# A change to a kernel

A Trainium2 kernel in raw Bass. Each change is traced through the code before it is run; then its result is given, and at the end why.

## The inputs

From the reference program:

~~~python
kernel_name = 'mk_prb_d1_jaxref_r8_b5fa3d'
~~~

The reference program's inputs, by name, type and shape:

~~~text
L0_attn_x: float32 [16, 256, 256]
L0_attn_gamma: float32 [256]
L0_attn_beta: float32 [256]
L0_attn_W1: float32 [128, 256]
L0_attn_b1: float32 [128]
L0_attn_W2: float32 [64, 128]
L0_attn_b2: float32 [64]
L0_attn_W3: float32 [1, 64]
L0_attn_b3: float32 [1]
L0_attn_Wqkv: float32 [192, 256]
L0_attn_bqkv: float32 [192]
L0_attn_Wout: float32 [256, 64]
L0_attn_bout: float32 [256]
L0_ffn_router: float32 [256, 8]
L0_ffn_w_up_gate: float32 [8, 256, 352]
L0_ffn_w_down: float32 [8, 176, 256]
L0_ffn_shared_w_up_gate: float32 [256, 1408]
L0_ffn_shared_w_down: float32 [704, 256]
~~~

## The kernel

This version passes the check below. Parts that the changes do not touch are left out, as marked.

~~~python
import concourse.bass as bass
from concourse import mybir
from contextlib import ExitStack
def lsn_attention_moe_block(
    nc: bass.Bass,
    x_d: bass.AP,
    gamma_d: bass.AP,
    beta_d: bass.AP,
    w1t_d: bass.AP,
    b1_d: bass.AP,
    w2t_d: bass.AP,
    b2_d: bass.AP,
# ... lines 13 to 24 left out
):
# ... lines 26 to 31 left out
    ds = bass.ds
    P = 128
    NB, S, D = x_d.shape
    DC = D // P
    NT = NB * S // P
    HALVES = S // P
    F1, G2 = w2t_d.shape
    KD = woutt_d.shape[0]
    HEADS, HD = 32, KD // 32
    TOPK = max(1, int(S * 0.1))
    ROUNDS = (TOPK + 7) // 8
    EPS = 1e-5
    SCALE = float(HD) ** -0.5
    E = router_d.shape[1]
    TOKENS = NB * S
    CAP = -(-TOKENS * 2 * 5 // (E * 4))
    SLOTS = E * CAP
    I = wdn_d.shape[1]
    TAIL = 64
    IM = I - TAIL
    J = swdn_d.shape[0]
    JC = (J - TAIL) // P
# ... lines 54 to 56 left out
    STEPS = P // STEP_ROWS
    BSTEPS = HALVES * STEPS
    R1 = 4
    R2 = 4
    NPE = CAP // P
    GPE = NPE // 2
    GB = 2 * GPE
# ... lines 64 to 69 stand in the diff
    slot_dram = nc.dram_tensor("slot_inputs", (SLOTS, D), f32, kind="Internal").ap()
    yslot_dram = nc.dram_tensor("slot_outputs", (SLOTS, D), f32, kind="Internal").ap()
    ctx = ExitStack()
    with ctx:
        def sb(name, shape, dt=f32):
            return ctx.enter_context(nc.sbuf_tensor(name, shape, dt))
        def sem(name):
            return ctx.enter_context(nc.semaphore(name))
        xn1 = sb("xn1", [P, NT, D])
        xT1 = sb("xT1", [P, DC, TOKENS])
# ... lines 80 to 93 left out
        earlier = sb("earlier", [P, P])
# ... lines 95 to 104 left out
        def halves(name, n, *dims):
            pair = []
            for half in ("high", "low"):
                pair.append(nc.alloc_sbuf_tensor_at(f"{name}_{half}", [P, *dims], f32r, offset=arena_at + 4 * taken[0]))
                part(n)
            return pair
# ... lines 111 to 176 left out
        assert taken[0] <= attn_base + 2 * TOPK * 2 * KD
        taken[0] = 0
        xe = [part(2 * D, 2) for _ in range(GPE)]
        wug = part(DC * 2 * I, DC)
        wdn = part(2 * D, 2)
        wug_r, wdn_r = [], []
        for i in range(2):
            wug_r.append(halves(f"wug{i}", DC * 2 * I, DC, 2 * I))
# ... lines 185 to 191 stand in the diff
        experts_end = taken[0]
        swug = part(DC * 2 * J, DC)
        swdn = part((JC + 1) * D, JC + 1)
        assert taken[0] <= attn_base
        taken[0] = attn_base
        swug_r = halves("swug", DC * 2 * J, DC, 2 * J)
        swdn_r = halves("swdn", (JC + 1) * D, JC + 1, D)
        xT_r = halves("xT", DC * 512, DC, 512)
# ... lines 200 to 210 left out
        ps = ctx.enter_context(nc.psum_tensor("ps", [P, 8, 512], f32))
# ... lines 212 to 214 left out
        ps_qkv = ps[:, 3, :].rearrange("p (h n) -> p h n", h=HALVES)
        ps_logit = ps[:, 4, 0:HALVES * E].rearrange("p (h n) -> p h n", h=HALVES)
        ps_before = ps[:, 7, 0:NT * E].rearrange("p (t e) -> p t e", e=E)
        ps_count = ps[:, 7, NT * E:2 * NT * E].rearrange("p (t e) -> p t e", e=E)
        PS2 = 3
        def ps_l2(s):
            return ps[:, 2 * (s % PS2):2 * (s % PS2) + 2, :]
        def ps2_before(s):
            if s >= PS2:
                return s - PS2
# ... lines 225 to 231 stand in the diff
            return ps[0:IM, 2 * (g % 2) + 1, 0:256]
        def ps_tail(g):
            return ps[:, 2 * (g % 2), 256:512]
        def ps_down(g):
            return ps[:, 4 + g % 2, :].rearrange("p (n d) -> p n d", n=2)
        consts_loaded = sem("consts_loaded")
        x_loaded = sem("x_loaded")
# ... lines 239 to 262 left out
        r1_dve = sem("r1_dve")
        r1_act = sem("r1_act")
        l2_done = sem("l2_done")
        r2_done = sem("r2_done")
        l3_done = sem("l3_done")
        batch_copied = sem("batch_copied")
# ... lines 269 to 271 left out
        gathered = [sem(f"gathered{h}") for h in range(HALVES)]
        attn_step = sem("attn_step")
        exp_ready = sem("exp_ready")
        xe_loaded = [sem(f"xe_loaded{i}") for i in range(GPE)]
        we_loaded = sem("we_loaded")
        we_high = sem("we_high")
        we_low = sem("we_low")
        xt_done = sem("xt_done")
        xt_high = sem("xt_high")
        xt_low = sem("xt_low")
        gu_done = sem("gu_done")
        silu_done = sem("silu_done")
        mul_done = sem("mul_done")
        h_high = sem("h_high")
        h_low = sem("h_low")
        down_done = sem("down_done")
        down_copied = sem("down_copied")
        y_stored = [sem(f"y_stored{i}") for i in range(2)]
        pads_zeroed = sem("pads_zeroed")
# ... lines 291 to 317 left out
        FOLDS = (12, 6, 3, 2, 1)
        SUBBED, PV_DONE = 4, 5
        AS = PV_DONE + len(FOLDS) + 2
# ... lines 321 to 323 left out
        CS = 3 * CT
        GROUPS = BSTEPS // 2
        def dve_rows(s):
            return (6, 6, 5, 4, 4, 5, 5, 5, 4, 5, 4, 6, 4, 4, 4, 4)[s % STEPS]
        passed = {name: sem(f"{name}_passed") for name in ("dve", "pe", "pool")}
# ... lines 329 to 338 stand in the diff
                (wdn[0:IM, 0, :], *(h[0:IM, 0, :] for h in wdn_r[i])),
                (wdn[TAIL:2 * TAIL, 1, :], *(h[TAIL:2 * TAIL, 1, :] for h in wdn_r[i])))]
        def expert_activations(g):
            return [(rows, sge[g % 2][rows, m, :], *(h[rows, m, :] for h in hTe_r[g % 2]))
                    for m, rows in enumerate((slice(0, IM), slice(TAIL, 2 * TAIL)))]
        block = ctx.enter_context(nc.Block())
        @block.sync
        def _(sp):
            def load_x(b):
                sp.dma_start(xn1[:, ds(b * HALVES, HALVES), :], x_t[:, ds(b * HALVES, HALVES), :]).then_inc(x_loaded, 16)
# ... lines 349 to 351 left out
            for dst, src in (
# ... lines 353 to 355 left out
                *((to[:, c:c + 1], src[c * P:(c + 1) * P].rearrange("(p o) -> p o", o=1))
                  for to, src in ((gamma, gamma_d), (beta, beta_d)) for c in range(DC)),
# ... lines 358 to 361 left out
                (b2[G2:2 * G2, :], b2_d.rearrange("(p o) -> p o", o=1)),
                (b3[:, :], b3_d.partition_broadcast(P)),
                (bout[:, :], bout_d.partition_broadcast(P)),
            ):
                sp.dma_start(dst, src).then_inc(consts_loaded, 16)
# ... lines 367 to 374 stand in the diff
            zv = slot_dram.rearrange("(k p n) d -> p k (n d)", k=NB, p=P)
            def store_batch(b):
                sp.dma_start(zv[:, ds(b, 1), :].rearrange("p k n -> p (k n)"), zeros).then_inc(slots_zeroed, 16)
# ... lines 378 to 388 stand in the diff
            def stage(b):
                sp.dma_start(xstage[:, :, :], xn1[:, ds(b * HALVES, HALVES), :]).then_inc(staged, 16)
                sp.dma_start(istage[:, :], slot_put[:, ds(b * (HALVES * 2), HALVES * 2)]).then_inc(staged, 16)
            stage(0)
# ... lines 393 to 438 stand in the diff
                sp.dma_start(resid, x_t[:, ds(c * CT, CT), :]).then_inc(resid_loaded, 16)
            load_resid(0)
            with sp.Fori(0, NCH - 1) as c:
                load_resid(c + 1)
                sp.dma_start(out_t[:, ds(c * CT, CT), :], fin).then_inc(out_stored, 16)
# ... lines 444 to 447 left out
        def _(pool):
# ... lines 449 to 477 left out
            def pace(b, op):
                if op % EVERY == 0:
                    wait_alone(pool, "pool", l2_done, b * BSTEPS + (BSTEPS + GATHER_AT + op * BSTEPS // ROW))
            def scatter_batch(b, before=None):
                wait_alone(pool, "pool", staged, b * 32 + 32)
                for h in range(HALVES):
                    for k in range(2):
                        if before is not None:
                            pace(before, TOPK + 2 * h + k)
                        pool.indirect_dma_start(
                            out=slot_dram, out_offset=bass.IndirectOffsetOnAxis(ap=istage[:, 2 * h + k:2 * h + k + 1], axis=0),
                            in_=xstage[:, h, :], in_offset=None, bounds_check=SLOTS - 1, oob_is_err=False).then_inc(scattered, 16)
            def gather_tile(b, h, first, paced):
                t = b * HALVES + h
                wait_alone(pool, "pool", idx_ready, t + 1)
                if not first:
                    wait_alone(pool, "pool", attn_step, (t - 2) * AS + PV_DONE)
# ... lines 495 to 503 stand in the diff
            LAST_PACED = [TOPK, (BSTEPS - GATHER_AT) * ROW // BSTEPS - (ROW - TOPK)]
            for b in range(EARLY):
                scatter_batch(b)
            for h in range(HALVES):
                gather_tile(0, h, True, TOPK)
            with pool.Fori(1, NB - EARLY + 1) as b:
                gather_tile(b, 0, False, TOPK)
                scatter_batch(b + (EARLY - 1), b)
# ... lines 512 to 529 stand in the diff
                split([(swug[:, c, :], swug_r[0][:, c, :], swug_r[1][:, c, :])], shared_high, shared_split, 2 * c)
                half = slice(c * ((JC + 1) // 2), (c + 1) * ((JC + 1) // 2))
                split([(swdn[:, half, :], swdn_r[0][:, half, :], swdn_r[1][:, half, :])], shared_high, shared_split, 2 * c + 1)
            with pool.Fori(0, NCH) as c:
                pool.wait_ge(sgu_done, START + c * (JC + 1))
                nc.gpsimd.tensor_copy(xT_r[0][:, :, :], xT1[:, :, ds(c * (CT * P), CT * P)]).then_inc(xT_split, 1)
                wait_alone(pool, "pool", xT_split, c * 2 + 1)
                nc.gpsimd.tensor_tensor(xT_r[1][:, :, :], xT1[:, :, ds(c * (CT * P), CT * P)], xT_r[0][:, :, :].bitcast(f32),
                                        ALU.subtract).then_inc(xT_split, 1)
                pool.wait_ge(down_done, GB * (E // 2))
                pool.wait_ge(y_stored[0], 16 * GB // 2 * (E // 2))
                pool.wait_ge(y_stored[1], 16 * GB // 2 * (E // 2))
                pool.wait_ge(comb_step, START + c * CS)
                pool.wait_ge(aoT_done, START + c)
                nc.gpsimd.tensor_copy(aos, qao[:, ds(c * CT, CT), :]).then_inc(ao_fetched, 1)
                nc.gpsimd.tensor_copy(ysidx[:, :, :], slot_get[:, ds(c * CT, CT), :]).then_inc(ysidx_ready, 1)
# ... lines 546 to 552 left out
                nc.gpsimd.tensor_tensor(resid, resid, xn1[:, ds(c * CT, CT), :], ALU.add).then_inc(resid_ready, 1)
# ... lines 554 to 557 left out
        def _(pe):
            pe.wait_ge(consts_loaded, CONSTS)
            pe.wait_ge(made, MADE)
            def transpose_first(b):
                pe.wait_ge(ln_step[0], START + b * LN[0] + (LN[0] - 1))
                pe.wait_ge(xT1_kept, START + b)
                for h in range(HALVES):
                    for c in range(DC):
                        last = nc.tensor.transpose(ps_t1[:, c, h * P:(h + 1) * P], xn1s[:, h, c * P:(c + 1) * P], ident[:, :])
                last.then_inc(t1_ready, 1)
            def router_logits(b):
                pe.wait_ge(xT1s_ready, START + b + 1)
                pe.wait_ge(logits_saved, START + b)
                for h in range(HALVES):
                    for c in range(DC):
                        last = nc.tensor.matmul(ps_logit[:, h, :], xT1s[:, c, h * P:(h + 1) * P], router[:, c, :],
                                                start=(c == 0), stop=(c == DC - 1))
                last.then_inc(logits_ready, 1)
            def transpose_second(b):
                pe.wait_ge(ln_step[1], START + b * LN[1] + LN[1])
                pe.wait_ge(xn2T_ready, START + b * DC)
                for h in range(HALVES):
                    for c in range(DC):
                        last = nc.tensor.transpose(ps_t2[:, c, h * P:(h + 1) * P], xn2s[:, h, c * P:(c + 1) * P], ident[:, :])
                last.then_inc(t2_ready, 1)
            def project(b):
                pe.wait_ge(xn2T_ready, START + b * DC + DC)
                pe.wait_ge(h_saved, START + b * 2)
                for c in range(DC):
                    last = nc.tensor.matmul(ps_h, w1t[:, c, :], xn2T[:, c, :], start=(c == 0), stop=(c == DC - 1))
                last.then_inc(h_ready, 1)
                pe.wait_ge(qkv_saved, START + b * 2)
                for h in range(HALVES):
                    for c in range(DC):
                        last = nc.tensor.matmul(ps_qkv[:, h, 0:3 * KD], xn2T[:, c, h * P:(h + 1) * P], wqkvt[:, c, :],
                                                start=(c == 0), stop=(c == DC - 1))
                last.then_inc(qkv_ready, 1)
# ... lines 595 to 605 left out
            def count_choices():
# ... lines 607 to 609 left out
                nc.tensor.matmul(ps[:, 7, NT * E:2 * NT * E], ones[:, :], hv, start=True, stop=True).then_inc(counts_ready, 1)
            def layer2(b, s, first):
                pe.wait_ge(r1_dve, b * BSTEPS + (s + 1))
                pe.wait_ge(r1_act, b * BSTEPS + (s + 1))
                if not (first and s < PS2):
                    pe.wait_ge(r2_done, b * BSTEPS + (ps2_before(s) + 1))
                for u in range(2):
                    for v in range(2):
                        last = nc.tensor.matmul(ps_l2(s)[v * G2:(v + 1) * G2, u, :], w2t[:, :],
                                                r1[:, s % R1, 4 * u + 2 * v:4 * u + 2 * v + 2, :], start=True, stop=True)
                last.then_inc(l2_done, 1)
            def layer3(steps, s):
                pe.wait_ge(r2_done, steps)
                q = s // 2
                at = 32 - 2 * q
                for c in range(4):
                    last = nc.tensor.matmul(ps[32 * c:32 * c + 32, 6, :], w3win[:, at:at + 32],
                                            r2[:, (s - 1 + c // 2) % R2, 512 * (c % 2):512 * (c % 2) + 512],
                                            start=(q == 0), stop=(q == GROUPS - 1))
                last.then_inc(l3_done, 1)
            def pair_batch(b, first):
                for s in range(BSTEPS):
# ... lines 632 to 636 left out
                    if s == 1 and not first:
                        layer3(b * BSTEPS, BSTEPS - 1)
                    elif s % 2 == 1 and s > 1:
                        if s == 3 and not first:
                            pe.wait_ge(sim_taken, b * HALVES)
                        layer3(b * BSTEPS + (s - 1), s - 2)
# ... lines 643 to 701 stand in the diff
                pe.wait_ge(xT_split, c * 2 + 2)
                for m in range(JC + 1):
                    if m == JC:
                        pe.wait_ge(ao_fetched, c + 1)
                        wait_alone(pe, "pe", aoT_low, START + c)
                        for n in range(CT):
                            last = nc.tensor.transpose(ps[0:KD, 4, n * P:(n + 1) * P], aos[:, n, :], ident[:, :])
                        last.then_inc(aoT_done, 1)
                    if 2 <= m < JC:
                        pe.wait_ge(smul_done, c * (JC + 1) + (m - 1))
                    for bank, at in ((2 * (m % 2), m * P), (2 * (m % 2) + 1, (JC + m) * P)) if m < JC else ((5, 2 * JC * P),):
                        for k in range(DC):
                            last = products(ps[:, bank, :], [w[:, k, at:at + P] for w in swug_r], [x[:, k, :] for x in xT_r],
                                            k == 0, k == DC - 1)
                    last.then_inc(sgu_done, 1)
                def down(n, ms):
                    for m in ms:
                        last = products(ps[:, 6 + n // 2, (n % 2) * D:(n % 2 + 1) * D], [h[:, m, n * P:(n + 1) * P] for h in hTs_r],
                                        [w[:, m, :] for w in swdn_r], m == 0, m == JC)
                    if m == JC:
                        last.then_inc(sdown_done, 1)
# ... lines 723 to 738 left out
        def _(act):
            act.wait_ge(consts_loaded, CONSTS)
            def keep_first(b):
                act.wait_ge(ln_step[0], START + b * LN[0] + (LN[0] - 1))
                nc.scalar.activation(xn1[:, ds(b * HALVES, HALVES), :], xn1s, ACT.Copy).then_inc(ln_step[0], 1)
                act.wait_ge(t1_ready, START + b + 1)
                act.wait_ge(logits_ready, START + b)
                nc.scalar.activation(xT1s, ps_t1, ACT.Copy).then_inc(xT1s_ready, 1)
                nc.scalar.activation(xT1[:, :, ds(b * S, S)], ps_t1, ACT.Copy).then_inc(xT1_kept, 1)
            def keep_second(b):
# ... lines 749 to 754 left out
                nc.scalar.activation(hneg[:, ds(b * S, S)], ps_h, ACT.Copy, scale=-1.0).then_inc(h_saved, 1)
                nc.scalar.activation(hb[:, ds(b * S, S)], ps_h, ACT.Identity, bias=b1[:, 0:1]).then_inc(h_saved, 1)
# ... lines 757 to 764 left out
            def relu1(b, s, first):
                if not (first and s < R1):
                    act.wait_ge(l2_done, b * BSTEPS + (s - R1 + 1))
                if s == 0:
                    act.wait_ge(batch_copied, b * 2 + 2)
                for k in range(dve_rows(s), STEP_ROWS):
                    at = step_rows(s)[k]
                    last = nc.scalar.activation(r1[:, s % R1, k, :], hneg_now, ACT.Relu, bias=hb_now[:, at:at + 1])
                last.then_inc(r1_act, 1)
            def relu2(steps, s, wait_group):
                act.wait_ge(l2_done, steps)
# ... lines 776 to 778 left out
                if wait_group is not None:
                    act.wait_ge(l3_done, wait_group)
                nc.scalar.activation(r2[:, s % R2, :].rearrange("p (u n) -> p u n", u=2), ps_l2(s), ACT.Relu, bias=b2[:, 0:1]).then_inc(r2_done, 1)
            def exp_scores(t):
                act.wait_ge(attn_step, t * AS + SUBBED)
                nc.scalar.activation(pve[:, :, KD:KD + HEADS], sc, ACT.Exp, scale=SCALE).then_inc(exp_ready, 1)
            def pair_batch(b, done):
                first = done == 0
                for s in range(BSTEPS):
# ... lines 788 to 793 left out
                    if not (first and back < 0):
                        relu2(b * BSTEPS + (back + 1), back % BSTEPS,
                              None if first and back < R2 else b * (BSTEPS // 2) + (back // 2 - 1))
                    if s % STEPS == EXP_AT and done > 1:
                        exp_scores(b * HALVES + (h - 4))
            pair_batch(0, 0)
            pair_batch(1, 1)
            with act.Fori(2, NB) as b:
# ... lines 802 to 856 stand in the diff
                    rows = slice(0, P) if m < JC else slice(KD, KD + TAIL)
                    act.wait_ge(smul_done, c * (JC + 1) + (m + 1))
                    nc.scalar.activation(hTs_r[0][rows, m, :], sgs[m % 2][rows], ACT.Copy).then_inc(shigh_done, 1)
                act.wait_ge(sdown_done, START + c * CT)
                for m in range(JC + 1):
                    if m == JC:
                        act.wait_ge(aoT_done, START + c + 1)
                        nc.scalar.activation(hTs_r[0][0:KD, JC, :], ps[0:KD, 4, :], ACT.Copy).then_inc(aoT_high, 1)
# ... lines 865 to 867 left out
                    if m < JC:
                        nc.scalar.activation(sgs[m % 2], ps[:, 2 * (m % 2), :], ACT.Silu).then_inc(ssilu_done, 1)
                    else:
                        nc.scalar.activation(sgs[m % 2][KD:KD + TAIL], ps[0:TAIL, 5, :], ACT.Silu).then_inc(ssilu_done, 1)
# ... lines 872 to 875 left out
        def _(dve):
# ... lines 877 to 892 left out
            def normalize(b, r):
                dve.wait_ge(rstd_ready[r], b + 1)
                dve.wait_ge(t2_ready if r else t1_ready, START + b)
                for h in range(HALVES):
                    nc.vector.tensor_scalar((xn2s if r else xn1s)[:, h, :], tokens(b, h), mv[:, r, h, 0:1],
                                            rstd[:, r, h:h + 1], ALU.subtract, ALU.mult).then_inc(ln_step[r], 1)
            def save_logits(b):
                dve.wait_ge(logits_ready, START + b + 1)
                nc.vector.tensor_copy(logits[:, ds(b * HALVES, HALVES), :], ps_logit).then_inc(logits_saved, 1)
# ... lines 902 to 909 left out
            dve.wait_ge(x_loaded, 16)
            statistics((0, 0))
            normalize(0, 0)
            def both_layernorms(b):
                dve.wait_ge(x_loaded, b * 16 + 32)
# ... lines 915 to 985 left out
            def copy_batch(b, first):
                if not first:
                    dve.wait_ge(r1_dve, b * BSTEPS)
                    dve.wait_ge(r1_act, b * BSTEPS)
                nc.vector.tensor_copy(hneg_now, hneg[:, ds(b * S, S)]).then_inc(batch_copied, 1)
                nc.vector.tensor_copy(hb_now, hb[:, ds(b * S, S)]).then_inc(batch_copied, 1)
                dve.wait_ge(batch_copied, b * 2 + 2)
            def relu1_begin(b, s, first):
                if not (first and s < R1):
                    dve.wait_ge(l2_done, b * BSTEPS + (s - R1 + 1))
            def relu1_row(s, k):
                at = step_rows(s)[k]
                row = nc.vector.tensor_scalar(r1[:, s % R1, k, :], hneg_now, hb_now[:, at:at + 1], 0.0, ALU.add, ALU.max)
                if k == dve_rows(s) - 1:
                    row.then_inc(r1_dve, 1)
            def zs(h):
                return [z_late if h else z0, z1, z0, z1]
            def take_sims(b):
                dve.wait_ge(l3_done, b * GROUPS + GROUPS)
                for h, z in enumerate((z0, z_late)):
                    nc.vector.scalar_tensor_tensor(z, ps_sim[:, h, :], b3[:, 0:1], off_diag[:, h, :], ALU.add, ALU.mult)\
                        .then_inc(sim_taken, 1)
            def topk_max(t, h, r):
                if r == 0:
                    wait_alone(dve, "dve", sim_taken, t + 1)
                else:
                    wait_alone(dve, "dve", topk_step, t * TS + 3 * r)
                nc.vector.max(top8[:, r, :], zs(h)[r]).then_inc(topk_step, 1)
            def topk_find(t, h, r):
                wait_alone(dve, "dve", topk_step, t * TS + (3 * r + 1))
                if r < ROUNDS - 1:
                    nc.vector.match_replace(zs(h)[r + 1], top8[:, r, :], zs(h)[r], LOWEST).then_inc(topk_step, 1)
                nc.vector.max_index(idx8[:, r, :], top8[:, r, :], zs(h)[r]).then_inc(topk_step, 1)
            def topk_rows(t, h, b):
                dve.wait_ge(topk_step, t * TS + TS)
                nc.vector.tensor_scalar(gidx[:, h, :], idx8[:, :, :].rearrange("p r k -> p (r k)"), batch_row[:, ds(b, 1)], None, ALU.add)\
                    .then_inc(idx_ready, 1)
            def weigh(t, h, n, first=False):
                if not first:
                    dve.wait_ge(attn_step, t * AS)
                dve.wait_ge(gathered[h], n * (16 * TOPK))
# ... lines 1027 to 1046 left out
            def fold(t, i):
                n = FOLDS[i]
                rows = TOPK - sum(FOLDS[:i])
                dve.wait_ge(attn_step, t * AS + (PV_DONE + i))
                nc.vector.tensor_tensor(pve[:, 0:n, :], pve[:, 0:n, :], pve[:, rows - n:rows, :], ALU.add).then_inc(attn_step, 1)
# ... lines 1052 to 1110 left out
                                scale(summed)
            pair_batch(0, 0)
            pair_batch(1, 1)
            with dve.Fori(2, NB) as b:
                pair_batch(b, 2)
            def weights_low(e):
# ... lines 1117 to 1190 stand in the diff
                    dve.wait_ge(shigh_done, c * (JC + 1) + (m + 1))
                    nc.vector.tensor_tensor(hTs_r[1][rows, m, :], sgs[m % 2][rows], hTs_r[0][rows, m, :].bitcast(f32), ALU.subtract)\
                        .then_inc(slow_done, 1)
                dve.wait_ge(sdown_done, START + c * CT)
                for m in range(JC + 1):
                    if m == JC:
                        dve.wait_ge(aoT_high, c + 1)
                        nc.vector.tensor_tensor(hTs_r[1][0:KD, JC, :], ps[0:KD, 4, :], hTs_r[0][0:KD, JC, :].bitcast(f32), ALU.subtract)\
                            .then_inc(aoT_low, 1)
                    dve.wait_ge(ssilu_done, c * (JC + 1) + (m + 1))
                    rows, bank = (slice(0, P), 2 * (m % 2) + 1) if m < JC else (slice(KD, KD + TAIL), 5)
# ... lines 1202 to 1253 left out
~~~

## The check

Each version is built for the chip and then run in the instruction-level simulator with its race detector on. The run must end, and the outputs must be finite and agree with the reference within bounds. A version can fail by a data race, a semaphore race, a deadlock, NaN or inf, wrong values, a read of memory that it has not written, or a refusal by the build. The simulator fills memory that was never written with NaN and refuses most reads of bytes that still belong to an earlier tile.

## Change 1, to the kernel above

~~~diff
--- before.py
+++ after.py
@@ -64,6 +64,7 @@
     CT = 4
     NCH = NT // CT
     BEHIND = 2
+    AHEAD = 2
     x_t = x_d.rearrange("b (h p) d -> p (b h) d", p=P)
     out_t = out_d.rearrange("b (h p) d -> p (b h) d", p=P)
     kv_dram = nc.dram_tensor("kv_rows", (TOKENS, 2 * KD), f32, kind="Internal").ap()
@@ -185,7 +186,7 @@
             wdn_r.append(halves(f"wdn{i}", 2 * D, 2, D))
             if i == 0:
                 assert taken[0] <= 2 * TOKENS
-        xTe_r = [halves(f"xTe{i}", DC * 256, DC, 256) for i in range(2)]
+        xTe_r = [halves(f"xTe{i}", DC * 256, DC, 256) for i in range(AHEAD + 1)]
         sge = [part(2 * 256, 2) for _ in range(2)]
         hTe_r = [halves(f"hTe{i}", 2 * 256, 2, 256) for i in range(2)]
         oute = [part(2 * D, 2) for _ in range(2)]
@@ -225,7 +226,8 @@
             return max(x for x in range(BSTEPS) if x % PS2 == s) - BSTEPS
         ps_sim = ps[:, 6, :].rearrange("p (h n) -> p h n", h=HALVES)
         def ps_xt(g):
-            return ps[:, 6 + g % 2, :].rearrange("p (c n) -> p c n", c=DC)
+            bank = (7, 4)[g] if g < 2 else 6 + g % 2
+            return ps[:, bank, :].rearrange("p (c n) -> p c n", c=DC)
         def ps_gate(g):
             return ps[0:IM, 2 * (g % 2), 0:256]
         def ps_up(g):
@@ -329,10 +331,12 @@
         def wait_alone(eng, name, what, value):
             eng.wait_ge(what, value)
             eng.sem_inc(passed[name], 1)
-        WEIGHTS_AT = {(0, 2): 1, (0, 8): 2, (1, 3): 3, (1, 8): 4, (2, 3): 5}
-        PEELED = 3
+        HIGH_AT = {2: 1, 7: 2, 12: 3, 17: 4, 22: 5}
+        LOW_AT = {3: 1, 8: 2, 13: 3, 18: 4, 23: 5}
+        ON_POOL = (0, 6, 7)
+        ALL = GB * (E // 2)
         EXP_AT = 0
-        EXP_GROUP = {(0, 8): NT - 3, (1, 6): NT - 2, (2, 5): NT - 1}
+        EXP_GROUP = {11: NT - 3, 22: NT - 2, 31: NT - 1}
         def expert_weights(i):
             return [(w, high, low) for w, high, low in (
                 (wug, *(h[:, :, :] for h in wug_r[i])),
@@ -367,8 +371,8 @@
             sp.wait_ge(made, 1)
             sp.dma_start(w3win[0:G2, 32:33], w3_d.rearrange("o g -> g o")).then_inc(consts_loaded, 16)
             sp.dma_start(w3win[G2:2 * G2, 33:34], w3_d.rearrange("o g -> g o")).then_inc(consts_loaded, 16)
-            AHEAD = 4
-            for b in range(1, AHEAD):
+            LOADS = 4
+            for b in range(1, LOADS):
                 sp.wait_ge(x_loaded, 16 * b)
                 load_x(b)
             sp.wait_ge(made, 2)
@@ -378,11 +382,11 @@
                 sp.wait_ge(qkv_saved, START + b * 2 + 2)
                 sp.dma_start(kv_dram[ds(b * S, S), :].rearrange("(h p) n -> p h n", p=P), kvs)\
                   .then_inc(kv_stored, 16)
-            with sp.Fori(0, NB - AHEAD) as b:
-                sp.wait_ge(x_loaded, b * 16 + 16 * AHEAD)
-                load_x(b + AHEAD)
+            with sp.Fori(0, NB - LOADS) as b:
+                sp.wait_ge(x_loaded, b * 16 + 16 * LOADS)
+                load_x(b + LOADS)
                 store_batch(b)
-            with sp.Fori(NB - AHEAD, NB) as b:
+            with sp.Fori(NB - LOADS, NB) as b:
                 store_batch(b)
             sp.wait_ge(route_done, 1)
             sp.wait_ge(ln_step[0], START + NB * LN[0])
@@ -393,46 +397,43 @@
             with sp.Fori(1, NB) as b:
                 sp.wait_ge(scattered, b * (16 * 2 * HALVES))
                 stage(b)
-            sp.wait_ge(r1_dve, NB * BSTEPS)
-            sp.wait_ge(r1_act, NB * BSTEPS)
-            def expert_rows(dram, j, g):
-                return dram[ds((j * 2 + g // GPE) * CAP, CAP), :].rearrange("(p n) d -> p n d", p=P)[:, 2 * (g % GPE):2 * (g % GPE) + 2, :]
+            sp.wait_ge(batch_copied, 2 * NB)
+            def expert_rows(dram, g):
+                return dram[ds(g // GPE * CAP, CAP), :].rearrange("(p n) d -> p n d", p=P)[:, 2 * (g % GPE):2 * (g % GPE) + 2, :]
             def load_weights(e):
                 sp.dma_start(wug, wug_d[ds(e, 1), :, :].rearrange("o (c p) m -> p (o c) m", p=P)).then_inc(we_loaded, 16)
                 sp.dma_start(wdn[0:IM, 0, :], wdn_d[ds(e, 1), 0:IM, :].rearrange("o p d -> p (o d)")).then_inc(we_loaded, 16)
                 sp.dma_start(wdn[TAIL:2 * TAIL, 1, :], wdn_d[ds(e, 1), IM:I, :].rearrange("o p d -> p (o d)"))\
                   .then_inc(we_loaded, 16)
-            def load_slots(j, g):
-                sp.dma_start(xe[g % GPE], expert_rows(slot_dram, j, g)).then_inc(xe_loaded[g % GPE], 16)
-            def store_group(j, g):
-                sp.wait_ge(down_copied, j * GB + (g + 1))
-                sp.dma_start(expert_rows(yslot_dram, j, g), oute[g % 2]).then_inc(y_stored[g % 2], 16)
-            def expert_pair(j, first, last):
-                for g in range(GB):
-                    if not (last and g + GPE >= GB):
-                        sp.wait_ge(xt_done, j * GB + (g + 1))
-                        load_slots(j, g + GPE)
-                    if not (first and g < 2):
-                        store_group(j, g - 2)
-                    if g % GPE == 1 and not (last and g > GPE):
-                        sp.wait_ge(we_low, j * 6 + (g // GPE + 1) * 3)
-                        load_weights(j * 2 + (g // GPE + 1))
+            def load_slots(g):
+                sp.dma_start(xe[g % GPE], expert_rows(slot_dram, g)).then_inc(xe_loaded[g % GPE], 16)
+            def store_group(g):
+                sp.wait_ge(down_copied, g + 1)
+                sp.dma_start(expert_rows(yslot_dram, g), oute[g % 2]).then_inc(y_stored[g % 2], 16)
             load_weights(0)
             sp.wait_ge(scattered, 16 * 2 * NT)
             for g in range(GPE):
-                load_slots(0, g)
+                load_slots(g)
+            sp.wait_ge(we_low, 3)
+            load_weights(1)
             sp.wait_ge(l3_done, NB * GROUPS)
             sp.dma_start(swug, swug_d.rearrange("(c p) m -> p c m", p=P)).then_inc(shared_loaded, 16)
             sp.dma_start(swdn[:, 0:JC, :], swdn_d[0:JC * P, :].rearrange("(c p) d -> p c d", p=P))\
               .then_inc(shared_loaded, 16)
             sp.dma_start(swdn[0:KD, JC, :], woutt_d).then_inc(shared_loaded, 16)
             sp.dma_start(swdn[KD:KD + TAIL, JC, :], swdn_d[JC * P:J, :]).then_inc(shared_loaded, 16)
-            expert_pair(0, True, False)
-            with sp.Fori(1, E // 2 - 1) as j:
-                expert_pair(j, False, False)
-            expert_pair(E // 2 - 1, False, True)
-            for g in (GB - 2, GB - 1):
-                store_group(E // 2 - 1, g)
+            for g in range(ALL):
+                if g + GPE < ALL:
+                    sp.wait_ge(xt_done, g + 1)
+                    load_slots(g + GPE)
+                if g >= BEHIND:
+                    store_group(g - BEHIND)
+                e = g // GPE + 1
+                if g % GPE == GPE - 1 and e + 1 < E:
+                    sp.wait_ge(we_low, 3 * e + 3)
+                    load_weights(e + 1)
+            for g in range(ALL - BEHIND, ALL):
+                store_group(g)
             sp.wait_ge(xt_done, GB * (E // 2))
             def load_resid(c):
                 sp.wait_ge(comb_step, START + c * CS)
@@ -495,9 +496,30 @@
                 for r in range(TOPK):
                     if r and r < paced:
                         pace(b, h * (ROW - TOPK) + r)
+                    if 0 < paced < TOPK and r == paced:
+                        zero_pads()
+                    if paced < r and (r - paced) % 3 == 0:
+                        wait_alone(pool, "pool", gu_done, GATHER_GROUP[b * HALVES + h] + (r - paced) // 3)
                     pool.indirect_dma_start(
                         out=kvg[:, h, r, :], out_offset=None, in_=kv_dram,
                         in_offset=bass.IndirectOffsetOnAxis(ap=gidx[:, h, r:r + 1], axis=0)).then_inc(gathered[h], 16)
+            def zero_pads():
+                pool.wait_ge(l2_done, NB * BSTEPS)
+                for high, low in (*wdn_r, *hTe_r):
+                    nc.gpsimd.memset(high[0:TAIL, 1, :].bitcast(f32), 0.0).then_inc(pads_zeroed, 1)
+                    nc.gpsimd.memset(low[0:TAIL, 1, :].bitcast(f32), 0.0).then_inc(pads_zeroed, 1)
+            def split(parts, high_done, low_done, done):
+                for i, (w, high, low) in enumerate(parts):
+                    nc.gpsimd.tensor_copy(high, w).then_inc(high_done, 1)
+                    wait_alone(pool, "pool", high_done, done + (i + 1))
+                    nc.gpsimd.tensor_tensor(low, w, high.bitcast(f32), ALU.subtract).then_inc(low_done, 1)
+                    wait_alone(pool, "pool", low_done, done + (i + 1))
+            def split_expert(e):
+                wait_alone(pool, "pool", we_loaded, (e + 1) * 48)
+                if e >= 2:
+                    wait_alone(pool, "pool", down_done, (e - 1) * GPE)
+                split(expert_weights(e % 2), we_high, we_low, 3 * e)
+            GATHER_GROUP = {NT - 3: 0, NT - 2: 4, NT - 1: 15}
             EARLY = 4
             EVERY = 1
             ROW = HALVES * TOPK + 4
@@ -512,18 +534,11 @@
                 gather_tile(b, 1, False, TOPK)
             for b in range(NB - EARLY + 1, NB):
                 for h in range(HALVES):
+                    if b == NB - 2 and h:
+                        split_expert(0)
                     gather_tile(b, h, False, TOPK if b < NB - 2 else LAST_PACED[h] if b == NB - 2 else 0)
-            def split(parts, high_done, low_done, before):
-                for i, (w, high, low) in enumerate(parts):
-                    nc.gpsimd.tensor_copy(high, w).then_inc(high_done, 1)
-                    wait_alone(pool, "pool", high_done, before + (i + 1))
-                    nc.gpsimd.tensor_tensor(low, w, high.bitcast(f32), ALU.subtract).then_inc(low_done, 1)
-                    wait_alone(pool, "pool", low_done, before + (i + 1))
-            for j in range(PEELED, E // 2):
-                for i in range(2):
-                    wait_alone(pool, "pool", we_loaded, (j * 2 + (i + 1)) * 48)
-                    wait_alone(pool, "pool", down_done, (j - 1) * GB + GPE * (i + 1))
-                    split(expert_weights(i), we_high, we_low, j * 6 + 3 * i)
+            for e in ON_POOL[1:]:
+                split_expert(e)
             pool.wait_ge(attn_step, AS * NT)
             pool.wait_ge(shared_loaded, 16 * 4)
             for c in range(DC):
@@ -643,59 +658,58 @@
             pair_batch(0, True)
             with pe.Fori(1, NB) as b:
                 pair_batch(b, False)
-            layer3(NB * BSTEPS, BSTEPS - 1)
             def products(to, weights, moving, first, last_one):
                 for i, (a, b) in enumerate(((0, 0), (0, 1), (1, 0))):
                     mm = nc.tensor.matmul(to, weights[a], moving[b], start=(first and i == 0), stop=(last_one and i == 2))
                 return mm
-            def transpose_slots(j, g, first):
-                if first and g < 2:
+            def transpose_slots(g):
+                if g == 1:
+                    pe.wait_ge(r2_done, NB * BSTEPS - 2)
+                if g == 2:
                     pe.wait_ge(sim_taken, NT)
-                else:
-                    pe.wait_ge(xt_low, j * GB + (g - 1))
-                pe.wait_ge(xe_loaded[g % GPE], j * 32 + (g // GPE + 1) * 16)
+                if g >= 3:
+                    pe.wait_ge(xt_low, g - 1)
+                pe.wait_ge(xe_loaded[g % GPE], (g // GPE + 1) * 16)
                 for n in range(2):
                     for c in range(DC):
                         last = nc.tensor.transpose(ps_xt(g)[:, c, n * P:(n + 1) * P],
                                                    xe[g % GPE][:, n, c * P:(c + 1) * P], ident[:, :])
                 last.then_inc(xt_done, 1)
-            def gate_up(j, g, first):
+            def gate_up(g):
                 i = g // GPE
                 if g % GPE == 0:
-                    pe.wait_ge(we_low, j * 6 + (3 * i + 3))
-                pe.wait_ge(xt_low, j * GB + (g + 1))
-                if not (first and g < 2):
-                    pe.wait_ge(mul_done, j * GB + (g - 1))
+                    pe.wait_ge(we_low, 3 * i + 3)
+                pe.wait_ge(xt_low, g + 1)
+                if g >= 2:
+                    pe.wait_ge(mul_done, g - 1)
                 for to, col, w in ((ps_gate(g), 0, IM), (ps_up(g), IM, IM), (ps_tail(g), 2 * IM, 2 * TAIL)):
                     for c in range(DC):
-                        last = products(to, [h[:, c, col:col + w] for h in wug_r[i]], [h[:, c, :] for h in xTe_r[g % 2]],
+                        last = products(to, [h[:, c, col:col + w] for h in wug_r[i % 2]], [h[:, c, :] for h in xTe_r[g % (AHEAD + 1)]],
                                         c == 0, c == DC - 1)
                 last.then_inc(gu_done, 1)
-            def down(j, g, first):
-                pe.wait_ge(h_low, j * GB + (g + 1))
-                if first and g == 0:
+            def down(g):
+                pe.wait_ge(h_low, g + 1)
+                if g == 0:
                     pe.wait_ge(pads_zeroed, 8)
-                if not (first and g < 2):
-                    pe.wait_ge(down_copied, j * GB + (g - 1))
-                i = (g // GPE) % 2
+                if g >= 2:
+                    pe.wait_ge(down_copied, g - 1)
+                i = g // GPE
                 for n in range(2):
                     for m, rows in enumerate((slice(0, IM), slice(0, P))):
                         last = products(ps_down(g)[:, n, :], [h[rows, m, n * P:(n + 1) * P] for h in hTe_r[g % 2]],
-                                        [h[rows, m, :] for h in wdn_r[i]], m == 0, m == 1)
+                                        [h[rows, m, :] for h in wdn_r[i % 2]], m == 0, m == 1)
                 last.then_inc(down_done, 1)
-            def expert_pair(j, first):
-                transpose_slots(j, 0, first)
-                for g in range(GB):
-                    if g < GB - 1:
-                        transpose_slots(j, g + 1, first)
-                    gate_up(j, g, first)
-                    if not (first and g < BEHIND):
-                        down(j, g - BEHIND, first)
-            expert_pair(0, True)
-            with pe.Fori(1, E // 2) as j:
-                expert_pair(j, False)
-            for g in range(GB - BEHIND, GB):
-                down(E // 2 - 1, g, False)
+            for g in range(AHEAD):
+                transpose_slots(g)
+            layer3(NB * BSTEPS, BSTEPS - 1)
+            for g in range(ALL):
+                if g + AHEAD < ALL:
+                    transpose_slots(g + AHEAD)
+                gate_up(g)
+                if g >= BEHIND:
+                    down(g - BEHIND)
+            for g in range(ALL - BEHIND, ALL):
+                down(g)
             pe.wait_ge(shared_split, 4)
             pe.wait_ge(down_copied, GB * (E // 2))
             with pe.Fori(0, NCH) as c:
@@ -802,55 +816,49 @@
                 pair_batch(b, 2)
             for back in range(LAG, 0, -1):
                 relu2(NB * BSTEPS - back + 1, BSTEPS - back, NB * (BSTEPS // 2) - 2)
-            act.wait_ge(r1_dve, NB * BSTEPS)
             def weights_high(e):
                 act.wait_ge(we_loaded, (e + 1) * 48)
                 if e >= 2:
                     act.wait_ge(down_done, (e - 1) * GPE)
                 for w, high, low in expert_weights(e % 2):
                     nc.scalar.activation(high, w, ACT.Copy).then_inc(we_high, 1)
-            def slots_high(j, g, first):
-                act.wait_ge(xt_done, j * GB + (g + 1))
-                if not (first and g < 2):
-                    act.wait_ge(gu_done, j * GB + (g - 1))
-                nc.scalar.activation(xTe_r[g % 2][0][:, :, :], ps_xt(g), ACT.Copy).then_inc(xt_high, 1)
-            def copy_down(j, g, first):
-                act.wait_ge(down_done, j * GB + (g + 1))
-                if not (first and g < 2):
-                    act.wait_ge(y_stored[g % 2], j * (GB // 2 * 16) + g // 2 * 16)
+            def slots_high(g):
+                act.wait_ge(xt_done, g + 1)
+                if g == 0:
+                    act.wait_ge(l2_done, NB * BSTEPS)
+                if g > AHEAD:
+                    act.wait_ge(gu_done, g - AHEAD)
+                nc.scalar.activation(xTe_r[g % (AHEAD + 1)][0][:, :, :], ps_xt(g), ACT.Copy).then_inc(xt_high, 1)
+            def copy_down(g):
+                act.wait_ge(down_done, g + 1)
+                if g >= 2:
+                    act.wait_ge(y_stored[g % 2], g // 2 * 16)
                 nc.scalar.activation(oute[g % 2], ps_down(g), ACT.Copy).then_inc(down_copied, 1)
-            def expert_pair(j, peeled):
-                first = peeled and j == 0
-                if not first:
-                    slots_high(j, 0, first)
-                for g in range(GB):
-                    if g < GB - 1 and not (first and g == 0):
-                        slots_high(j, g + 1, first)
-                    act.wait_ge(gu_done, j * GB + (g + 1))
-                    if not (first and g < 2):
-                        act.wait_ge(h_low, j * GB + (g - 1))
-                    nc.scalar.activation(sge[g % 2][0:IM, 0, :], ps_gate(g), ACT.Silu)
-                    nc.scalar.activation(sge[g % 2][TAIL:2 * TAIL, 1, :], ps_tail(g)[0:TAIL], ACT.Silu).then_inc(silu_done, 1)
-                    if not (first and g < BEHIND):
-                        copy_down(j, g - BEHIND, first)
-                    act.wait_ge(mul_done, j * GB + (g + 1))
-                    for rows, h, high, low in expert_activations(g):
-                        last = nc.scalar.activation(high, h, ACT.Copy)
-                    last.then_inc(h_high, 1)
-                    if peeled and (j, g) in WEIGHTS_AT:
-                        weights_high(WEIGHTS_AT[j, g])
-                    if peeled and (j, g) in EXP_GROUP:
-                        exp_scores(EXP_GROUP[j, g])
-            weights_high(0)
-            for g in range(2):
-                slots_high(0, g, True)
+            def expert_group(g):
+                if g + AHEAD < ALL:
+                    slots_high(g + AHEAD)
+                act.wait_ge(gu_done, g + 1)
+                if g >= 2:
+                    act.wait_ge(h_low, g - 1)
+                nc.scalar.activation(sge[g % 2][0:IM, 0, :], ps_gate(g), ACT.Silu)
+                nc.scalar.activation(sge[g % 2][TAIL:2 * TAIL, 1, :], ps_tail(g)[0:TAIL], ACT.Silu).then_inc(silu_done, 1)
+                if g >= BEHIND:
+                    copy_down(g - BEHIND)
+                act.wait_ge(mul_done, g + 1)
+                for rows, h, high, low in expert_activations(g):
+                    last = nc.scalar.activation(high, h, ACT.Copy)
+                last.then_inc(h_high, 1)
+                if g in HIGH_AT:
+                    weights_high(HIGH_AT[g])
+                if g in EXP_GROUP:
+                    exp_scores(EXP_GROUP[g])
+            for g in range(AHEAD):
+                slots_high(g)
             exp_scores(NT - 4)
-            for j in range(PEELED):
-                expert_pair(j, True)
-            for j in range(PEELED, E // 2):
-                expert_pair(j, False)
-            for g in range(GB - BEHIND, GB):
-                copy_down(E // 2 - 1, g, False)
+            for g in range(ALL):
+                expert_group(g)
+            for g in range(ALL - BEHIND, ALL):
+                copy_down(g)
             act.wait_ge(down_done, GB * (E // 2))
             with act.Fori(0, NCH) as c:
                 def high(m):
@@ -1117,74 +1125,70 @@
                 for i, (w, high, low) in enumerate(expert_weights(e % 2)):
                     dve.wait_ge(we_high, 3 * e + (i + 1))
                     nc.vector.tensor_tensor(low, w, high.bitcast(f32), ALU.subtract).then_inc(we_low, 1)
-            def slots_low(j, g):
-                dve.wait_ge(xt_high, j * GB + (g + 1))
-                nc.vector.tensor_tensor(xTe_r[g % 2][1][:, :, :], ps_xt(g), xTe_r[g % 2][0][:, :, :].bitcast(f32), ALU.subtract)\
-                    .then_inc(xt_low, 1)
-            def gate_times_up(j, g):
-                dve.wait_ge(silu_done, j * GB + (g + 1))
+            def slots_low(g):
+                dve.wait_ge(xt_high, g + 1)
+                x = xTe_r[g % (AHEAD + 1)]
+                nc.vector.tensor_tensor(x[1][:, :, :], ps_xt(g), x[0][:, :, :].bitcast(f32), ALU.subtract).then_inc(xt_low, 1)
+            def gate_times_up(g):
+                dve.wait_ge(silu_done, g + 1)
                 for (rows, h, high, low), up in zip(expert_activations(g), (ps_up(g), ps_tail(g)[TAIL:2 * TAIL])):
                     last = nc.vector.tensor_tensor(h, h, up, ALU.mult)
                 last.then_inc(mul_done, 1)
-            def activations_low(j, g):
-                dve.wait_ge(h_high, j * GB + (g + 1))
+            def activations_low(g):
+                dve.wait_ge(h_high, g + 1)
                 for rows, h, high, low in expert_activations(g):
                     last = nc.vector.tensor_tensor(low, h, high.bitcast(f32), ALU.subtract)
                 last.then_inc(h_low, 1)
-            def expert_pair(j, peeled):
-                first = peeled and j == 0
-                if not first:
-                    slots_low(j, 0)
-                for g in range(GB):
-                    if g < GB - 1 and not (first and g == 0):
-                        slots_low(j, g + 1)
-                    gate_times_up(j, g)
-                    activations_low(j, g)
-                    if first and g < 2 * ROUNDS:
-                        h, r = divmod(g, ROUNDS)
-                        topk_max(NT - 2 + h, h, r)
-                        topk_find(NT - 2 + h, h, r)
-                        if r == ROUNDS - 1:
-                            topk_rows(NT - 2 + h, h, NB - 1)
-                    if peeled and (j, g) in WEIGHTS_AT:
-                        weights_low(WEIGHTS_AT[j, g])
-                    if peeled and (j, g) in ATTENTION_AT:
-                        last_attention(*ATTENTION_AT[j, g])
-            ATTENTION_AT = {
-                (0, 0): (NT - 4, 3), (0, 1): (NT - 4, 4),
-                (0, 5): (NT - 3, 0), (0, 6): (NT - 3, 1), (0, 7): (NT - 3, 2), (0, 9): (NT - 3, 3), (1, 0): (NT - 3, 4),
-                (1, 3): (NT - 2, 0), (1, 4): (NT - 2, 1), (1, 5): (NT - 2, 2), (1, 7): (NT - 2, 3), (1, 8): (NT - 2, 4),
-                (2, 1): (NT - 1, 0), (2, 2): (NT - 1, 1), (2, 4): (NT - 1, 2), (2, 6): (NT - 1, 3), (2, 7): (NT - 1, 4)}
+            def last_topk(t, *rounds):
+                for r in rounds:
+                    topk_max(t, t % 2, r)
+                    topk_find(t, t % 2, r)
+                    if r == ROUNDS - 1:
+                        topk_rows(t, t % 2, NB - 1)
+            def expert_group(g):
+                if g + AHEAD < ALL:
+                    slots_low(g + AHEAD)
+                gate_times_up(g)
+                activations_low(g)
+                if g in LOW_AT:
+                    weights_low(LOW_AT[g])
+                if g in TOPK_AT:
+                    last_topk(*TOPK_AT[g])
+                if g in ATTENTION_AT:
+                    last_attention(*ATTENTION_AT[g])
+            TOPK_AT = {1: (NT - 2, 0, 1), 2: (NT - 2, 2), 3: (NT - 2, 3), 6: (NT - 1, 0), 11: (NT - 1, 1), 13: (NT - 1, 2), 14: (NT - 1, 3)}
+            SCORES, SUMS = range(4), range(4, 8)
+            ATTENTION_AT = {0: (NT - 4, 4), 4: (NT - 4, 5), 5: (NT - 4, 6), 6: (NT - 4, 7)}
+            for t, scores, sums in ((NT - 3, (7, 8, 9, 10), (12, 15, 16, 17)), (NT - 2, (18, 19, 20, 21), (23, 24, 25, 26)),
+                                    (NT - 1, (27, 28, 29, 30), (32, 33, 34, 35))):
+                for g, i in zip(scores + sums, (*SCORES, *SUMS)):
+                    ATTENTION_AT[g] = (t, i)
             def last_attention(t, i):
                 h = t % 2
                 if i == 0:
                     weigh(t, h, t // 2 + 1)
                 if i == 1:
                     add_pairs(t)
+                if i == 2:
                     find_max(t)
-                if i == 2:
+                if i == 3:
                     less_max(t)
-                if i == 3:
+                if i == 4:
                     times_values(t, h)
+                if i == 5:
                     fold(t, 0)
-                if i == 4:
-                    for f in range(1, len(FOLDS)):
+                if i == 6:
+                    for f in (1, 2, 3):
                         fold(t, f)
+                if i == 7:
+                    fold(t, 4)
                     invert(t)
                     scale(t)
+            for g in range(AHEAD):
+                slots_low(g)
             take_sims(NB - 1)
-            dve.wait_ge(l3_done, NB * GROUPS)
-            dve.wait_ge(r1_act, NB * BSTEPS)
-            for high, low in (*wdn_r, *hTe_r):
-                nc.vector.memset(high[0:TAIL, 1, :].bitcast(f32), 0.0).then_inc(pads_zeroed, 1)
-                nc.vector.memset(low[0:TAIL, 1, :].bitcast(f32), 0.0).then_inc(pads_zeroed, 1)
-            weights_low(0)
-            for g in range(2):
-                slots_low(0, g)
-            for j in range(PEELED):
-                expert_pair(j, True)
-            for j in range(PEELED, E // 2):
-                expert_pair(j, False)
+            for g in range(ALL):
+                expert_group(g)
             with dve.Fori(0, NCH) as c:
                 def low(m):
                     rows = slice(0, P) if m < JC else slice(KD, KD + TAIL)
~~~

### Trace

1. Hunks in order.
- `AHEAD = 2` constant.
- `xTe_r` grows from 2 to 3 pairs in the arena; `sge`, `hTe_r` and `oute` shift up.
- `ps_xt`: g=0 takes bank 7, g=1 bank 4, later g bank 6 + g%2.
- Tables `HIGH_AT`, `LOW_AT`, `ON_POOL`, `ALL`, `EXP_GROUP`.
- SP: `AHEAD` becomes `LOADS`; the wait before `load_weights(0)` becomes `batch_copied`; the expert loop is unrolled.
- Pool: `zero_pads`, `split_expert`, gathers gated on `gu_done`; experts 0, 6, 7 are split there.
- PE: flat loop, two transposes ahead, final `layer3` after two transposes.
- ACT: flat loop, expert 0 weights removed, `l2_done` wait before slot 0.
- DVE: flat loop, memsets and expert 0 lows removed, top-k and attention respread.

2. Sizes. `ps_xt` fills a 512-float bank as DC x 256. `HIGH_AT` steps by 5, and `ON_POOL` with it names experts 0..7, which fits GPE=5, E=8, GB=10, ALL=40, and hence CAP=1280, TOKENS=4096. `ps_qkv`, the 16-entry `dve_rows` and `l3` grouping fit S=256, so HALVES=2, BSTEPS=32, NB=16, NT=32, TOPK=25, ROUNDS=4. AS=5+5+2=12.

3. Space. The growth is 2 x 512 floats = 4 KiB per partition inside an arena. `attn_base` comes from an omitted line, so the assertion `taken[0] <= attn_base` cannot be summed. It is left as a residual risk.

4. Does early loading overwrite live data? The kept assertion puts xe, wug, wdn and the first weight halves inside `2 * TOKENS` floats, the size of hneg plus hb. Their last readers are the copies that raise `batch_copied` to 32, and SP waits `batch_copied, 2 * NB`. The arena map itself is omitted, but wait and assertion agree. For later buffers, `slots_high(0)` and `zero_pads` wait `l2_done` = 512. Layer2 waits both r1 semaphores, so r1 and the `_now` copies are finished by then. swug still waits `l3_done` = 256. Whether any of sge, hTe or oute reaches r2 is not shown.

5. PSUM at the hand-over. Bank 4 belongs to `ps_l2(s)` with s%3==2. The last such s is 29 (30 uses banks 0-1, 31 uses 2-3). Its relu2 makes `r2_done` 480+30=510, and `transpose_slots(1)` waits `NB * BSTEPS - 2` = 510. That is exact. Bank 7 shows only routing counts, and xe is loaded after SP's `route_done` and the scatters. Bank 6 at g=2 waits `sim_taken, NT`.

6. Later bank reuse. g=3 (bank 7, last used by g=0) waits `xt_low` 2; g=4 (bank 6, last g=2) waits 3; g=39 (bank 7, last g=37) waits 38. Each covers g-2. `ps_down(0)` is bank 4, last used by slot 1. Before `down(0)`, `gate_up(1)` has waited `xt_low` 2, after both readers. Banks 0-3 for `gate_up(0)` and `gate_up(1)`: the last `layer3` waits `r2_done` 512 earlier on PE.

7. Does the moved `layer3` make a cycle? DVE runs `slots_low(0)`, `slots_low(1)`, then `take_sims`, which waits `l3_done` 256. PE issues transposes 0 and 1, then that `layer3`, without needing `take_sims`. ACT's tail relu2 needs `l3_done` 254; `pair_batch` has already issued group 14, giving 255. No cycle.

8. xTe rotation. `slots_high(g)` for g>2 waits `gu_done, g - AHEAD`. At g=3 that is 1, so `gate_up(0)` has left pair 0; at g=39 it is 37, `gate_up(36)`, same pair (39%3=36%3=0). DVE's low writes follow `xt_high`. Exact.

9. Steady loop at g=10. PE: transpose 12 needs `xt_low` 11 (DVE trip 8); `gate_up(10)` needs `xt_low` 11, `mul_done` 9 and `we_low` 9; `down(8)` needs `h_low` 9 and `down_copied` 7. ACT: `slots_high(12)` needs `gu_done` 10; `copy_down(8)` needs `down_done` 9 and `y_stored[0]` 64 (stores 0,2,4,6). Every wait points to an earlier trip or an earlier instruction of the same trip. The last `slots` call is at g=37, and the final loops drain down, copy and store for 38 and 39.

10. Weights. Pool raises `we_high`/`we_low` to 3 for expert 0. ACT's expert 1 increments come after group 2, hence after `gate_up(0)` saw `we_low` 3. Expert 2 at group 7 waits `down_done` 5; `down(4)` runs in PE trip 6. Expert 5 finishes at DVE trip 23, `we_low` 18. SP at g=24 waits 18 and loads 6; Pool waits `we_loaded` 336 and `down_done` 25. Then `we_low` 21 at SP g=29 loads 7, and Pool waits `down_done` 30. `gate_up(30)` and `gate_up(35)` need 21 and 24. The mixed incrementers are chained, and each `load_weights` follows the full prior lows, so no two weight loads share `we_loaded` in flight.

11. Could Pool stall? `split_expert(0)` sits between tiles 28 and 29, needing only `batch_copied` and the completed scatters; these are issued by the earlier batches. Tile 29 then runs with `LAST_PACED[1]`. `zero_pads` runs only if `0 < paced < TOPK`; with ROW=54 that holds for GATHER_AT 1..14, and GATHER_AT is omitted. A value of 0 would give 25 and leave `pads_zeroed` at 0, but the old pacing formula already treats it as a positive lag. Eight memsets meet `pads_zeroed` 8, and PE needs them only in `down(0)`. Pad rows 0:64 of m=1 are disjoint from the split's rows.

12. Gather gates. Tile 29 waits at most `gu_done` 7 and is weighed at DVE trip 7, after `gate_up(6)` is possible. Tile 30 gets `idx_ready` 31 at trip 3, waits up to 4+8=12, and is weighed at 18. Tile 31 gets 32 at trip 14, waits up to 15+8=23, and is weighed at 27. Keys 29, 30 and 31 exist; the symbolic loop has paced=TOPK, so the dictionary is never indexed there.

13. Attention. Tile 28 resumes with `times_values` at trip 0, the same operation the old table started with. Its folds end at trip 6; tile 29 starts at 7. `less_max` falls at 10, 21 and 30, ACT's exps at the ends of 11, 22 and 31, `times_values` at 12, 23 and 32. ACT's exp 11 needs only DVE trip 10's tail, and DVE trip 11 needs ACT work placed before that exp. Folds 0; 1,2,3; 4 cover all five. gidx[:,1] is rewritten at trip 14, after `weigh(29)` saw the gather complete.

14. Legality. Pool's copies, subtracts and memsets use SBUF only, and among the memories the Trainium skill bars GpSimd from PSUM alone. Pool waits `high_done` before reading the high half.

15. Weighing. No printed line gives a failure. The riskiest access is the transpose of slot 1 into bank 4 while the pair phase is ending; `pe.wait_ge(r2_done, NB * BSTEPS - 2)` closes it exactly. What remains is the unseen arena map and the 4 KiB of growth. The forecast is a pass.

Verdict before the run: it passes the check (chance of passing: 77 in 100).

### Result

The version failed with a data race.

~~~text
RaceCondition: Serialization hazard (Pool instruction with Q7 core 4 reading SBUF partitions 64-79 then Pool instruction with Q7 core 0 reading SBUF partitions 64-79): the earlier instruction completes at semaphore $137 >= 6000 and engine Pool has only waited for $137 >= 5600 when the current instruction issues; two Q7 cores both reading, or both writing, the same 16 SBUF partitions at the same time can corrupt data and hang the Pool engine (seen on trn2 hardware). Make the Pool engine wait for the earlier instruction's completion before it issues the current one.
Earlier instruction:
I-1551 :  PL DMACopy out=[dt.float32@arena_set+23552:[[31392, 128], [1, 128]]] in=[dt.float32@kv_rows_set:[[128, 4096], [1, 128]], dt.uint32@gidx_set+24:[[64, 128], [1, 1]], R[Pool_last_index_1549]] queue=qPoolDynamic mode=Copy oob_is_err=True cce_op=AluOpType.bypass single_packet=False ant_dge_precooked=False  update:S[gathered0]+=16
Current instruction:
I-1566 :  PL TensorCopy out=[dt.float32r@wdn0_high_51_set+33024:[[512, 64], [1, 256]]] in=[dt.float32@arena_set+2012608:[[31392, 64], [1, 256]]]  update:S[we_high]++1
~~~

## Trying a fix

The message sets tile 28's last gather (`gidx` column 24, `gathered[0]` reaching 15*16*25 = 6000) against `split_expert(0)`'s copy into `wdn0_high`. Pool knows only 5600, tile 26. The gather reads offsets on partitions 64-79 with core 4; the copy starts at `TAIL`, so core 0 reads those partitions. The change put this split directly behind the gathers, and `we_loaded` orders none of them. `split_expert(6)` has the same slip: `down_done` 25 needs only DVE trip 24, while tile 31 is weighed at 27. `load_weights(0)` also precedes SP's full `scattered` wait. Pool must wait for all issued gathers and scatters before splitting; inside `split_expert` covers each call. For expert 0 the counts are 6000 and 5600, later 6400 each.

~~~diff
--- before.py
+++ after.py
@@ -516,4 +516,7 @@
                     wait_alone(pool, "pool", low_done, done + (i + 1))
             def split_expert(e):
+                wait_alone(pool, "pool", scattered, 16 * 2 * NT)
+                for h in range(HALVES):
+                    wait_alone(pool, "pool", gathered[h], (NB - 1 - h if e == 0 else NB) * (16 * TOPK))
                 wait_alone(pool, "pool", we_loaded, (e + 1) * 48)
                 if e >= 2:
~~~

Every offset read by an earlier gather or scatter is complete before a copy starts at partition 64, and the existing `low_done` waits protect the gathers that follow a split. The new waits count only DMAs that Pool has already issued, so they add no cycle, and later increments are issued after them. They use no space. The unseen arena map, with the earlier memsets and the third `xTe` pair, could still hide another fault. Chance of passing: 83 in 100.

The patched version passed the check.

The run confirms that Pool's added waits close the reported pair; the patched version was not run on a chip. It cures the fault and keeps the split on Pool, giving up any overlap of those copies with unfinished gathers. "Pool must wait for all issued gathers and scatters" goes too far: of a split's three parts only the last starts at partition 64, so the parts before it need no such wait, and a DMA that Pool already knows to be complete needs none either. Whether an earlier wait already covers the `scattered` wait and expert 0's wait for 5600 depends in part on left-out lines, so their need is unproven.

## Why change 1 failed

The message gives the read-read rule; Pool counts its cores from the operand's start partition. Before the change the Vector engine and ScalarE split expert 0, and Pool's first split, behind `down_done` 25, followed `weigh(31)` at `(2, 1)`, trip 21.

The hazard is real on trn2. Yet Pool had waited for `wug`'s copy and subtract, and the Trainium skill makes each Q7 strict FIFO, which suggests core 4 was past the gather (not run).

The trace in hindsight. Step 11 looked at the very spot, "`split_expert(0)` sits between tiles 28 and 29", and asked only whether Pool could stall. Its "needing only `batch_copied` and the completed scatters" left out the gathers of tile 28. Its "completed scatters" has SP's own `scattered` wait behind it only for fifteen of the sixteen batches: SP issues `load_weights(0)` after it has waited for `scattered` 960, and before its wait for 1024. Step 14 then tested the new Pool instructions for PSUM and for `high_done` inside a split, saying the skill bars GpSimd "from PSUM alone". It never compared a split with the gather in front of it, though the skill says Pool order is no barrier between cores.

Under the message's rule, the slice `TAIL:2 * TAIL` and the absence in Pool's printed lines of any wait for tile 28's gathers or for their consumer showed the gap, so step 15's "No printed line gives a failure" does not hold. Step 10 checked `down_done` 25 for the weights and did not ask whether it also covers tile 31's gathers, weighed only at trip 27. No run reported that second place; the patched version waits there too.

To carry over. When a Pool instruction is moved behind another, a gather or scatter included, compare operand start partitions: a slice starting at 64 reaches partitions 64-79 with core 0, while an operand starting at 0 reaches them with core 4. Where two cores would both read, or both write, the same 16 partitions, Pool must already know the earlier instruction to be complete, by a wait that covers it or an explicit drain.
